# A change to a kernel

A Trainium2 kernel in raw Bass. Each change is traced through the code before it is run; then its result is given, and at the end why.

## The inputs

The reference program's inputs, by name, type and shape:

~~~text
L0_attn_x: float32 [4, 1024, 256]
L0_attn_qkv_w: float32 [768, 256]
L0_attn_qkv_b: float32 [768]
L0_attn_proj_w: float32 [256, 256]
L0_attn_proj_b: float32 [256]
L0_ffn_centroids: float32 [8, 256]
L0_ffn_ln_g: float32 [8, 256]
L0_ffn_ln_b: float32 [8, 256]
L0_ffn_w1: float32 [8, 1024, 256]
L0_ffn_b1: float32 [8, 1024]
L0_ffn_w2: float32 [8, 256, 1024]
L0_ffn_b2: float32 [8, 256]
~~~

## The kernel

This version passes the check below. Parts that the changes do not touch are left out, as marked.

~~~python
import concourse.bass as bass
from concourse import mybir
from contextlib import ExitStack
F32 = mybir.dt.float32
BF16 = mybir.dt.bfloat16
I32 = mybir.dt.int32
U32 = mybir.dt.uint32
ALU = mybir.AluOpType
ACT = mybir.ActivationFunctionType
AX = mybir.AxisListType
P = 128
BATCH, SEQ, DIM = 4, 1024, 256
HEADS, HD = 16, 16
NTOK = BATCH * SEQ
NT = NTOK // P
DC = DIM // P
NE, FF = 8, 1024
FC = FF // P
QH = 4
# ... lines 20 to 22 left out
QW = 512
NSPLIT = 3
SROWS = 6 * HD
RS = 3
MROWS = 3
NEG = -1.0e30
EPS = 1e-5
# ... lines 30 to 37 stand in the diff
EARLY = 5
C_ID, C_MASK, C_LT, C_IOTA, C_RIOTA, C_IOTAP, C_BLK, C_SLOT, C_ID32, C_TRI, C_END = (
    0, 128, 256, 384, 392, 400, 401, 433, 472, 504, 568)
class Step:
    def __init__(self, const, reg=None, unroll=1):
        self.const, self.reg, self.unroll = const, reg, unroll
    def __add__(self, k):
        return Step(self.const + k, self.reg, self.unroll)
    def value(self):
        return self.const if self.reg is None else self.reg * self.unroll + self.const
    def within(self, total):
        return self.reg is not None or 0 <= self.const < total
    def ring(self, n):
        assert self.reg is None or self.unroll % n == 0
        return self.const % n
# ... lines 53 to 61 left out
def wait(eng, sem, step, per=1, plus=0, alone=None):
    if step.reg is None:
        if per * step.const + plus > 0:
            eng.wait_ge(sem, per * step.const + plus)
    else:
        assert per * step.const + plus > 0
        eng.wait_ge(sem, step.reg * (per * step.unroll) + (per * step.const + plus))
        if alone is not None:
            eng.sem_inc(alone, 1)
def wait_dma(eng, sems, step, count=1, alone=None):
    n = len(sems)
    slot = step.ring(n)
    if step.reg is None:
        eng.wait_ge(sems[slot], 16 * count * (step.const // n + 1))
    else:
        eng.wait_ge(sems[slot], step.reg * (16 * count * step.unroll // n) + 16 * count * (step.const // n + 1))
        if alone is not None:
            eng.sem_inc(alone, 1)
def program(nc, x, w_qkv, b_qkv, w_proj, b_proj, cent, w_exp, cols, b2, consts, rope, out):
    ctx = ExitStack()
    with ctx:
        def sem(name):
            return ctx.enter_context(nc.semaphore(name))
# ... lines 85 to 91 stand in the diff
        w1b = arena[:, NE * W2C:NE * W2C + 2 * W1C].rearrange("p (r n) -> p r n", r=2)
        v_all = arena[:, late:late + NT * DIM].rearrange("p (t n) -> p t n", t=NT)
        spare = late + NT * DIM
        cst = ctx.enter_context(nc.sbuf_tensor("cst", [P, C_END], F32))
        ident = cst[:, C_ID:C_ID + P]
        eps = ctx.enter_context(nc.sbuf_tensor("eps", [P, 1], F32))[:, :]
        slot_tab = ctx.enter_context(nc.sbuf_tensor("slot_tab", [1, 2, NSLOT], I32))
# ... lines 99 to 104 stand in the diff
        bp = ctx.enter_context(nc.sbuf_tensor("b_proj", [1, DIM], F32))
        bpp = ctx.enter_context(nc.sbuf_tensor("b_proj_parts", [1, NSPLIT, DIM], BF16))
        bp3 = ctx.enter_context(nc.sbuf_tensor("b_proj_rows", [NSPLIT, DIM], BF16))
        ones3 = ctx.enter_context(nc.sbuf_tensor("ones_rows", [NSPLIT, P], BF16))
        ct = ctx.enter_context(nc.sbuf_tensor("centroids", [P, DC, NE], F32))
# ... lines 110 to 113 left out
        def load_w1(sp, S):
            e = sp.value_load(slot_tab[0:1, 0, bass.ds(S.value(), 1)], min_val=0, max_val=NE - 1)
            sp.dma_start(w1b[:, S.ring(2), :],
                         w_exp[bass.ds(e, 1), :, 0:W1C].rearrange("a p n -> (a p) n")).then_inc(s_w1[S.ring(2)], 16)
        def load_first(sp):
            sp.dma_start(bp[:, :], b_proj.partition_broadcast(1)).then_inc(s_bl, 16)
# ... lines 120 to 125 left out
        def split_bias(pool):
            pool.memset(ones3[:, :], 1.0).then_inc(s_bs, 1)
            pool.wait_ge(s_bl, 16)
            for j in range(NSPLIT - 1):
# ... lines 130 to 132 left out
                pool.tensor_tensor(bpp[:, NSPLIT - 1, :] if last else bp[:, :], bp[:, :], bpp[:, j, :],
                                   ALU.subtract).then_inc(s_bs, 1)
                pool.wait_ge(s_bs, 3 + 2 * j)
        with nc.sbuf_tensor("q_stack", [SROWS + MROWS, RS, QH, SEQ], BF16) as qs, \
                nc.sbuf_tensor("k_stack", [SROWS + MROWS, RS, QH, SEQ], BF16) as ks:
            s_stk = [sem(f"stack_loaded{i}") for i in range(RS)]
            s_st = [s for i in range(2) for s in [sem(f"parts_stored{i}")] * 2]
            phase_project(nc, x, w_qkv, b_qkv, consts, rope, parts_d, arena, v_all, cst, ident, eps,
                          qs, ks, s_stk, s_st, s_cst, started, gate)
            phase_attention(nc, w_exp, s_w, parts_d, v_all, arena, spare, cst, ident, qs, ks, s_stk, s_st,
# ... lines 143 to 151 stand in the diff
    def put(stack, at, width, kind, part):
        sp.dma_start(stack[at:at + HD * width:width, r, :, :],
                     parts_d[kind, part, rows, toks].rearrange("(h d) n -> d h n", d=HD)).then_inc(s_stk[r], 16)
    for at, width, qp in ((0, 3, 0), (3 * HD, 2, 1), (5 * HD, 1, 2)):
        for j in range(width):
            put(qs, at + j, width, 0, qp)
            put(ks, at + j, width, 1, j)
def phase_project(nc, x, w_qkv, b_qkv, consts, rope, parts_d, arena, v_all, cst, ident, eps,
                  qs, ks, s_stk, s_st, s_cst, started, gate):
    with ExitStack() as ctx:
        def sb(name, shape, dt=F32):
            return ctx.enter_context(nc.sbuf_tensor("A_" + name, shape, dt))
        def ps(name, shape, dt=F32):
            return ctx.enter_context(nc.psum_tensor("A_" + name, shape, dt))
        def sem(name):
            return ctx.enter_context(nc.semaphore("A_" + name))
        R = 4
        place = [0]
# ... lines 170 to 186 left out
        st = sb("st", [P, R, 6])
        mv = sb("mv", [P, R, 2])
        sd = sb("sd", [P, R, 3])
        ps_z = [ps(f"ps_z{i}", [P, DC * P]) for i in range(2)]
# ... lines 191 to 193 left out
        s_x = [sem(f"x_loaded{i}") for i in range(R)]
# ... lines 195 to 198 left out
        s_bs = sem("bn_stats")
        s_rs = sem("reciprocal")
        s_nb = sem("shift")
        s_z = sem("z_ready")
        s_tz = sem("z_transposed")
# ... lines 204 to 206 left out
        s_v = sem("v_biased")
# ... lines 208 to 399 left out
def phase_attention(nc, w_exp, s_w, parts_d, v_all, arena, spare, cst, ident, qs, ks, s_stk, s_st,
                    load_first, load_bias_rows, split_bias, gate):
    with ExitStack() as ctx:
        def sb(name, shape, dt=F32):
            return ctx.enter_context(nc.sbuf_tensor("B_" + name, shape, dt))
        def ps(name, shape, dt=F32):
            return ctx.enter_context(nc.psum_tensor("B_" + name, shape, dt))
        def sem(name):
            return ctx.enter_context(nc.semaphore("B_" + name))
        R = RS
# ... lines 410 to 412 left out
        scale = float(HD) ** -0.5
# ... lines 414 to 441 left out
        s_rc = sem("reciprocal")
        subs = [(c, kb, max(0, kb - 4 * c) * P) for c in range(2) for kb in range(4 * c + 4)]
        diag = [i for i, (c, kb, _) in enumerate(subs) if kb >= 4 * c]
        ends = [max(i for i, s in enumerate(subs) if s[0] == c) for c in range(2)]
        assert len(subs) == SUB
        order = (7, 3, 6, 0, 5, 1, 4, 2)
# ... lines 448 to 451 left out
        for at in range(0, NBLK, 4):
# ... lines 453 to 458 left out
        queue = iter(range(UNITS))
# ... lines 460 to 479 left out
        def wait_full(eng, i, item, alone=None):
            wait(eng, s_full, i, ITEMS, number(i, item) + 1, alone)
        def wait_free(eng, i, item, alone=None):
# ... lines 483 to 489 left out
        with nc.Block() as block:
# ... lines 491 to 613 left out
            def _(pe):
                pe.wait_ge(s_ones, 2)
                def put_item(i, k, slot):
                    for item in [e[2] for e in plan if e[0] == k and e[1] == slot]:
# ... lines 618 to 633 left out
                        else:
# ... lines 635 to 646 left out
                            mm.then_inc(s_full, 1)
# ... lines 648 to 655 left out
                def pv(Q, s):
# ... lines 657 to 668 left out
                    mm.then_inc(s_pv, 1)
                def emit(i):
                    for k in range(SUB):
# ... lines 672 to 676 left out
                        put_item(i, k, 0)
                        if QV.within(NQ):
                            pv(QV, sv)
                        if Q.within(NQ):
# ... lines 681 to 687 stand in the diff
            return ctx.enter_context(nc.sbuf_tensor("C_" + name, shape, dt))
        def ps(name, shape, dt=F32):
            return ctx.enter_context(nc.psum_tensor("C_" + name, shape, dt))
# ... lines 691 to 703 stand in the diff
        top = sb("top", [P, 2, 3, G])
        ge = sb("ge", [P, G, NE])
        pick = sb("pick", [P, G, NE])
        pm = sb("pm", [P, G])
        hot = sb("hot", [P, 2, G + 1, NE], BF16)
        rank = sb("rank", [P, G, NE])
        mine = sb("mine", [P, G, NE])
        posf = sb("posf", [P, G])
        posi = sb("posi", [P, 2, G], I32)
        seen = sb("seen", [P, NE])
        lt = sb("lt", [P, 2, P], BF16)
# ... lines 715 to 734 stand in the diff
        s_cc = sem("centroids_centred")
        s_pad0 = sem("pad_row_ready")
        s_to = sem("o_transposed")
        s_ot = sem("oT_ready")
        s_pj = sem("projected")
        s_x2 = sem("x2")
        s_bn = sem("bn_stats")
        s_v = sem("variance")
        s_d1 = sem("sqrt1")
        s_c1 = sem("first_scale_chain")
        s_c2 = sem("second_scale_chain")
        s_d2 = sem("sqrt2")
        s_sb = sem("scales_and_shifts")
        s_zz = sem("zz_ready")
        s_tl = sem("tail_ready")
        s_tz = sem("x2_transposed")
        s_zt = sem("xT_ready")
        s_af = sem("affinity")
        s_tp = sem("top_chain")
        s_hot = sem("one_hot")
        s_ta = sem("top_scaled")
        s_ex = sem("exp")
        s_al = sem("alpha_chain")
        s_rk = sem("rank_products")
        s_rc = sem("rank_chain")
# ... lines 760 to 799 stand in the diff
                pool.memset(padrow[:, :], 0.0).then_inc(s_pad0, 1)
                pool.wait_ge(s_pad0, 1)
# ... lines 802 to 831 stand in the diff
                    if t < NT:
                        act.wait_ge(s_to, t + 1)
                        if t >= R:
                            act.wait_ge(s_pj, t + 1 - R)
                        act.activation(oT[:, t % R, :, :].rearrange("p c n -> p (c n)"), ps_o[t % 2][:, :], ACT.Copy).then_inc(s_ot, 1)
                    t = n - 1
                    if 0 <= t < NT:
                        act.wait_ge(s_tz, t + 1)
# ... lines 840 to 996 stand in the diff
                pe.wait_ge(s_b3, 16 * NSPLIT)
                for n in range(-2, NT + 5):
                    t = n + 1
                    if 0 <= t < NT:
                        pe.wait_ge(s_ot, t + 1)
                        if t >= 2:
                            pe.wait_ge(s_x2, t - 1)
                        pe.matmul(ps_p[t % 2][:, :], ones3[:, :], bp3[:, :], start=True, stop=False)
                        for c in range(DC):
                            mm = pe.matmul(ps_p[t % 2][:, :], oT[:, t % R, c, :], wp[:, c, :], start=False, stop=(c == DC - 1))
                        mm.then_inc(s_pj, 1)
                    t = n + 2
                    if t < NT:
                        if t >= 2:
                            pe.wait_ge(s_ot, t - 1)
                        for c in range(DC):
                            mm = pe.transpose(ps_o[t % 2][:, c * P:(c + 1) * P], v_all[:, t, c * P:(c + 1) * P], ident)
                        mm.then_inc(s_to, 1)
                    if n == -1:
                        pe.wait_ge(s_ones, 1)
# ... lines 1017 to 1052 stand in the diff
        def ps(name, shape, dt=F32):
            return ctx.enter_context(nc.psum_tensor("D_" + name, shape, dt))
# ... lines 1055 to 1062 stand in the diff
        res = sb("res", [P, 2, DIM])
# ... lines 1064 to 1070 stand in the diff
        s_r = [sem(f"relu{i}") for i in range(2)]
        s_m2 = sem("outputs")
        s_y = sem("y")
        s_res = sem("result")
        s_out = [sem(f"out_stored{i}") for i in range(RD)]
        def steps(eng, emit):
            run_steps(eng, emit, -1, 4, NSLOT - 3, NSLOT + 1, RD)
        def expert(eng, S):
            return eng.value_load(slot_tab[0:1, 0, bass.ds(S.value(), 1)], min_val=0, max_val=NE - 1)
# ... lines 1080 to 1099 stand in the diff
                        load_w1(sp, S)
                steps(sp, emit)
            @block.gpsimd
            def _(pool):
                def emit(n):
                    S = n + -1
                    if S.within(NSLOT):
                        wait(pool, s_res, S, 1, 1, alone=gate)
                        pool.indirect_dma_start(out, bass.IndirectOffsetOnAxis(ap=rows[:, S.ring(RD), 2 * DIM + 1:PAYW].bitcast(U32), axis=0),
                                                res[:, S.ring(2), :], None, bounds_check=NTOK - 1, oob_is_err=False).then_inc(s_out[S.ring(RD)], 16)
                steps(pool, emit)
                for i in range(RD):
                    pool.wait_ge(s_out[i], 16 * ((NSLOT + RD - 1 - i) // RD))
            @block.scalar
            def _(act):
                def emit(n):
                    S = n
                    if S.within(NSLOT):
# ... lines 1118 to 1120 left out
                        for c in range(HC):
                            act.activation(hr[:, S.ring(2), c, :], ps_h[0][:, c, :], ACT.Relu,
                                           bias=col[:, bass.ds(e, 1), 2 * DC + c]).then_inc(s_r[0], 1)
                    S = n + 1
                    if S.within(NSLOT):
# ... lines 1126 to 1128 left out
                        for c in range(DC):
                            act.activation(xT[:, S.ring(2), c, :], ps_x[:, c, :], ACT.Identity,
                                           bias=col[:, bass.ds(e1, 1), DC + c], scale=col[:, bass.ds(e1, 1), c]).then_inc(s_xt, 1)
                steps(act, emit)
            @block.vector
            def _(dve):
                def emit(n):
                    S = n
                    if S.within(NSLOT):
# ... lines 1138 to 1140 left out
                        for c in range(HC, FC):
                            dve.tensor_scalar(hr[:, S.ring(2), c, :], ps_h[1][:, c - HC, :], col[:, bass.ds(e, 1), 2 * DC + c], 0.0,
                                              ALU.add, ALU.max).then_inc(s_r[1], 1)
                    S = n + -1
                    if S.within(NSLOT):
# ... lines 1146 to 1148 left out
                        dve.tensor_tensor(y[:, S.ring(2), :], ps_y[S.ring(2)][:, :], b2r[:, bass.ds(e * DIM, DIM)], ALU.add).then_inc(s_y, 1)
# ... lines 1150 to 1158 left out
            def _(pe):
                def emit(n):
                    S = n
                    if S.within(NSLOT):
# ... lines 1163 to 1165 left out
                        for f in range(FC):
# ... lines 1167 to 1172 left out
                            if f % HC == HC - 1:
                                mm.then_inc(s_m1[f // HC], 1)
                    S = n + 1
                    if S.within(NSLOT):
                        wait_dma(pe, s_rl, S)
# ... lines 1178 to 1180 left out
                        mm.then_inc(s_tx, 1)
                    S = n + -1
                    if S.within(NSLOT):
# ... lines 1184 to 1191 left out
                        mm.then_inc(s_m2, 1)
                steps(pe, emit)
def kernel(**inputs):
# ... lines 1195 to 1201 left out
    consts = np.zeros((P, C_END), np.float32)
    p = np.arange(P)
    consts[:, C_ID:C_ID + P] = np.eye(P)
    consts[:, C_MASK:C_MASK + P] = np.where(p[None, :] > p[:, None], np.float32(NEG), np.float32(0))
    consts[:, C_LT:C_LT + P] = p[:, None] < p[None, :]
    consts[:, C_IOTA:C_IOTA + NE] = np.arange(NE)
    consts[:, C_RIOTA:C_RIOTA + NE] = NE - np.arange(NE)
    consts[:, C_IOTAP] = (NTOK + p).astype(np.int32).view(np.float32)
    consts[:, C_BLK:C_BLK + NT] = P * np.arange(NT)
    consts[:, C_SLOT:C_SLOT + NSLOT] = np.arange(NSLOT)
    consts[:, C_ID32:C_ID32 + NT] = (P * np.arange(NT)[None, :] + p[:, None]).astype(np.int32).view(np.float32)
    consts[:, C_TRI:C_TRI + NE * NE] = np.tril(np.ones((NE, NE))).reshape(1, -1)
    half = HD // 2
    freqs = (np.float32(1.0) / np.float32(10000.0) ** (np.arange(half, dtype=np.float32) / np.float32(half))).astype(np.float32)
    angles = np.arange(SEQ, dtype=np.float32)[:, None] * freqs[None, :]
    cos, sin = np.cos(angles), np.sin(angles)
    rope = np.concatenate([cos, cos, -sin, sin], axis=1).astype(np.float32)
    def per_feature(name):
# ... lines 1220 to 1239 left out
~~~

## The check

Each version is built for the chip and then run in the instruction-level simulator with its race detector on. The run must end, and the outputs must be finite and agree with the reference within bounds. A version can fail by a data race, a semaphore race, a deadlock, NaN or inf, wrong values, a read of memory that it has not written, or a refusal by the build. The simulator fills memory that was never written with NaN and refuses most reads of bytes that still belong to an earlier tile. The race detector takes semaphore waits and drains, with what follows from them, as order. Queue order serves between TensorE's matmuls and transposes, except in the row-tile case below; on another engine it does not order a compute instruction's write after an earlier compute instruction's read, whatever the distance. It also counts as data races, when nothing orders them, two engines on one PSUM bank and 32-partition quadrant, reads included; two matmuls from different row tiles of one tiling mode into one bank and quadrant; and two Pool instructions in which different Q7 cores both read or both write the same 16 partitions, the cores being counted from each operand's start partition. A wait on an engine's compute instruction covers its earlier compute instructions. Most reads of SBUF or PSUM bytes last written under another tensor's name are refused, padding included.

## Change 1, to the kernel above

~~~diff
--- before.py
+++ after.py
@@ -30,8 +30,9 @@
 NSLOT = (NTOK + NE * (P - 1)) // P
 REGION = NTOK + P
 DUMMY_ROW = NE * REGION
-ND = NSLOT - NT
 G = KB
+GROUPS = (8, 8, 8, 4, 4)
+RD = 4
 PAYW = 2 * DIM + 2
 W1C, W2C = DC * FF, FC * DIM
 WCOLS = W1C + W2C
@@ -85,7 +86,7 @@
         def dram(name, shape, dt):
             return nc.dram_tensor(name, shape, dt, kind="Internal").ap()
         parts_d = dram("qk_parts", [2, NSPLIT, DIM, NTOK], BF16)
-        pay_d = dram("payload", [DUMMY_ROW + ND * P, PAYW], F32)
+        pay_d = dram("payload", [DUMMY_ROW + P, PAYW], F32)
         arena = ctx.enter_context(nc.sbuf_tensor("arena", [P, NE * WCOLS], F32))
         late = EARLY * WCOLS
         w2s = arena[:, 0:NE * W2C]
@@ -99,6 +100,7 @@
         s_cst = sem("consts_loaded")
         s_w = sem("second_weights_loaded")
         s_w1 = [sem(f"first_weights_loaded{i}") for i in range(2)]
+        s_rl = [sem(f"rows_loaded{i}") for i in range(RD)]
         started = sem("started")
         gate = sem("passed")
         wp = ctx.enter_context(nc.sbuf_tensor("w_proj", [P, DC, DIM], F32))
@@ -143,9 +145,13 @@
                             load_first, load_bias_rows, split_bias, gate)
         col = ctx.enter_context(nc.sbuf_tensor("ffn_columns", [P, NE, 2 * DC + FC], F32))
         b2r = ctx.enter_context(nc.sbuf_tensor("ffn_bias2", [P, NE * DIM], F32))
-        phase_route(nc, x, pay_d, load_w1, cols, b2, cst, ident, eps, slot_tab, col, b2r,
+        rows = ctx.enter_context(nc.sbuf_tensor("rows", [P, RD, PAYW], F32))
+        def load_rows(sp, S):
+            at = sp.value_load(slot_tab[0:1, 1, bass.ds(S.value(), 1)], min_val=0, max_val=DUMMY_ROW)
+            sp.dma_start(rows[:, S.ring(RD), :], pay_d[bass.ds(at, P), :]).then_inc(s_rl[S.ring(RD)], 16)
+        phase_route(nc, x, pay_d, load_w1, load_rows, cols, b2, cst, ident, eps, slot_tab, col, b2r,
                     wp, bp3, ones3, ct, v_all, [arena[:, at:at + G * DIM] for at in (late - 2 * G * DIM, late - G * DIM, spare, spare + G * DIM)], s_wl, s_b3)
-        phase_ffn(nc, pay_d, w2s, w1b, s_w1, load_w1, ident, slot_tab, col, b2r, out, gate)
+        phase_ffn(nc, rows, s_rl, w2s, w1b, s_w1, load_w1, load_rows, ident, slot_tab, col, b2r, out, gate)
 def load_stack(sp, Q, qs, ks, parts_d, s_stk):
     r, q = Q.ring(RS), Q.value()
     rows, toks = bass.ds((q % QB) * (QH * HD), QH * HD), bass.ds((q // QB) * SEQ, SEQ)
@@ -681,7 +687,7 @@
                             scores(Q, s, 3)
                         put_item(i, k, 1)
                 steps(pe, emit)
-def phase_route(nc, x, pay_d, load_w1, cols, b2, cst, ident, eps, slot_tab, col, b2r,
+def phase_route(nc, x, pay_d, load_w1, load_rows, cols, b2, cst, ident, eps, slot_tab, col, b2r,
                 wp, bp3, ones3, ct, v_all, free, s_wl, s_b3):
     with ExitStack() as ctx:
         def sb(name, shape, dt=F32):
@@ -691,13 +697,16 @@
         def sem(name):
             return ctx.enter_context(nc.semaphore("C_" + name))
         R = 4
-        NG = NT // G
-        HG = G // 2
+        NG = len(GROUPS)
         LAST = NG - 1
+        starts = [sum(GROUPS[:g]) for g in range(NG + 1)]
+        group_of = [g for g in range(NG) for _ in range(GROUPS[g])]
+        RP = 2 * G
+        assert starts[NG] == NT
         xx = [a.rearrange("p (t n) -> p t n", t=G) for a in free]
         oT = sb("oT", [P, R, DC, P])
         xT = sb("xT", [P, R, DC, P])
-        pay = sb("pay", [P, 2, G, PAYW])
+        pay = sb("pay", [P, RP, PAYW])
         st = sb("st", [P, R, 6])
         mv = sb("mv", [P, 2, G, 2])
         sd = sb("sd", [P, 2, 10, G])
@@ -715,20 +724,21 @@
         ones = sb("ones", [P, P])
         ctc = sb("centred", [P, DC, NE])
         padrow = sb("padrow", [P, PAYW])
-        padi = sb("padi", [1, NE], I32)
         cnt = sb("cnt", [1, NE])
         more = sb("more", [1, NE, NT])
-        ns = sb("ns", [1, 3, NE])
+        ns = sb("ns", [1, 2, NE])
+        step = sb("step", [1, 2, NE])
+        ends = sb("ends", [1, NE + 1])
         tri = sb("tri", [1, NE, NE])
         tab = sb("tab", [1, NSLOT, NE])
-        tab2 = sb("tab2", [1, NSLOT, NE])
-        es = sb("es", [1, 2, NSLOT])
+        tab2 = sb("tab2", [1, 2, NSLOT, NE])
+        es = sb("es", [1, 4, NSLOT])
         ps_o = [ps(f"ps_o{i}", [P, DC * P]) for i in range(2)]
         ps_p = [ps(f"ps_p{i}", [P, DIM]) for i in range(2)]
         ps_z = ps("ps_z", [P, DC * P])
         ps_a = [ps(f"ps_a{i}", [P, G, NE]) for i in range(2)]
         ps_k = ps("ps_k", [P, G + 1, NE])
-        s_x = [sem(f"x_loaded{i}") for i in range(2 * NG)]
+        s_x = [sem(f"x_loaded{i}") for i in range(2 * NT // G)]
         s_pre = sem("preset")
         s_ones = sem("ones_preset")
         s_cs = sem("centroid_sums")
@@ -760,40 +770,46 @@
         s_sn = sem("seen")
         s_ps = sem("position")
         s_id = sem("token_numbers")
-        s_sc = [sem(f"scattered{i}") for i in range(2)]
-        s_pi = sem("pad_rows_found")
+        s_sc = [sem(f"scattered{i}") for i in range(NG)]
         s_end = sem("table_chain")
         s_tab = sem("slot_table")
-        s_pad = sem("pads_written")
-        s_dum = sem("dummy_rows_written_and_ffn_loaded")
-        def tile(t):
-            return t // G % 2, t % G
+        s_pad = sem("pad_rows_written")
+        s_fl = sem("ffn_loaded")
+        def place(t):
+            g = group_of[t]
+            return g, g % 2, t - starts[g]
+        def pay_free(eng, t):
+            if t >= RP:
+                eng.wait_ge(s_sc[group_of[t - RP]], 16 * GROUPS[group_of[t - RP]])
+        pace = [min(2, 1 + g // 2) for g in range(NG)]
+        copied_at = [starts[group_of[t] + 1] + 4 + (t - starts[group_of[t]]) // pace[group_of[t]] for t in range(starts[LAST])]
+        assert copied_at == sorted(copied_at)
+        def after(n, m):
+            return [g for g in range(NG) if starts[g + 1] + m == n]
         with nc.Block() as block:
             @block.sync
             def _(sp):
-                def load_x(g):
-                    for h in range(2):
-                        row = (g * G + h * HG) * P
-                        sp.dma_start(xx[g][:, h * HG:(h + 1) * HG, :],
-                                     x[row:row + HG * P, :].rearrange("(t p) n -> p t n", p=P)).then_inc(s_x[g * 2 + h], 16)
+                for h in range(2 * NT // G):
+                    row = h * G // 2 * P
+                    sp.dma_start(xx[h // 2][:, h % 2 * G // 2:(h % 2 + 1) * G // 2, :],
+                                 x[row:row + G // 2 * P, :].rearrange("(t p) n -> p t n", p=P)).then_inc(s_x[h], 16)
+                sp.dma_start(col[:, :, :], cols).then_inc(s_fl, 16)
+                sp.dma_start(b2r[:, :], b2.partition_broadcast(P)).then_inc(s_fl, 16)
+                sp.wait_ge(s_pad0, 2)
+                for e in range(NE + 1):
+                    sp.dma_start(pay_d[e * REGION:e * REGION + P, :], padrow[:, :]).then_inc(s_pad, 16)
+                sp.wait_ge(s_fl, 32)
+                sp.wait_ge(s_pad, 16 * (NE + 1))
+                sp.wait_ge(s_tab, 2)
+                sp.wait_ge(s_zz, 2 * G)
+                sp.wait_ge(s_tl, 2 * G)
+                sp.wait_ge(s_tz, 2 * G)
+                load_w1(sp, Step(0))
                 for g in range(NG):
-                    load_x(g)
-                sp.dma_start(col[:, :, :], cols).then_inc(s_dum, 16)
-                sp.dma_start(b2r[:, :], b2.partition_broadcast(P)).then_inc(s_dum, 16)
-                sp.wait_ge(s_pad0, 2)
-                for k in range(ND):
-                    sp.dma_start(pay_d[DUMMY_ROW + k * P:DUMMY_ROW + (k + 1) * P, :], padrow[:, :]).then_inc(s_dum, 16)
-                sp.wait_ge(s_pi, 1)
-                for e in range(NE):
-                    at = sp.value_load(padi[0:1, e:e + 1], min_val=0, max_val=DUMMY_ROW - P)
-                    sp.dma_start(pay_d[bass.ds(at, P), :], padrow[:, :]).then_inc(s_pad, 16)
-                sp.wait_ge(s_tab, 2)
-                sp.wait_ge(s_zz, NT // 2)
-                sp.wait_ge(s_tl, NT // 2)
-                sp.wait_ge(s_tz, NT // 2)
-                load_w1(sp, Step(0))
-                sp.wait_ge(s_dum, 16 * (2 + ND))
-                sp.wait_ge(s_pad, 16 * NE)
+                    sp.wait_ge(s_sc[g], 16 * GROUPS[g])
+                for S in range(2):
+                    load_rows(sp, Step(S))
+                load_w1(sp, Step(1))
             @block.gpsimd
             def _(pool):
                 pool.memset(ones[:, :], 1.0).then_inc(s_ones, 1)
@@ -802,30 +818,27 @@
                 pool.tensor_copy(padrow[:, 2 * DIM + 1:PAYW].bitcast(I32),
                                  cst[:, C_IOTAP:C_IOTAP + 1].bitcast(I32)).then_inc(s_pad0, 1)
                 for g in range(NG):
-                    if g >= 2:
-                        pool.wait_ge(s_sc[g % 2], 16 * G * (g // 2))
-                    pool.tensor_copy(pay[:, g % 2, :, 2 * DIM + 1].bitcast(I32),
-                                     cst[:, C_ID32 + g * G:C_ID32 + (g + 1) * G].bitcast(I32)).then_inc(s_id, 1)
+                    for t in (starts[g], starts[g + 1] - 1):
+                        pay_free(pool, t)
+                    at = starts[g] % RP
+                    pool.tensor_copy(pay[:, at:at + GROUPS[g], 2 * DIM + 1].bitcast(I32),
+                                     cst[:, C_ID32 + starts[g]:C_ID32 + starts[g + 1]].bitcast(I32)).then_inc(s_id, 1)
                     pool.wait_ge(s_id, g + 1)
                     pool.wait_ge(s_ps, g + 1)
                     pool.wait_ge(s_al, 2 * (g + 1))
-                    for i in range(G):
-                        t = g * G + i
+                    for t in range(starts[g], starts[g + 1]):
+                        i = t - starts[g]
                         pool.wait_ge(s_zz, t + 1)
                         pool.wait_ge(s_tl, t + 1)
                         pool.indirect_dma_start(pay_d[:, :], bass.IndirectOffsetOnAxis(ap=posi[:, g % 2, i:i + 1].bitcast(U32), axis=0),
-                                                pay[:, g % 2, i, :], None).then_inc(s_sc[g % 2], 16)
-                for i in range(2):
-                    pool.wait_ge(s_sc[i], 16 * NT // 2)
+                                                pay[:, t % RP, :], None).then_inc(s_sc[g], 16)
             @block.scalar
             def _(act):
                 def scaled(t):
-                    r, i = tile(t)
-                    g = t // G
+                    g, r, i = place(t)
                     act.wait_ge(s_sb, 4 * (g + 1))
-                    if g >= 2:
-                        act.wait_ge(s_sc[r], 16 * G * (g // 2))
-                    act.activation(pay[:, r, i, 0:DIM], xx[g][:, i, :], ACT.Identity, bias=sd[:, r, 6, i:i + 1],
+                    pay_free(act, t)
+                    act.activation(pay[:, t % RP, 0:DIM], xx[t // G][:, t % G, :], ACT.Identity, bias=sd[:, r, 6, i:i + 1],
                                    scale=sd[:, r, 5, i:i + 1]).then_inc(s_zz, 1)
                 for n in range(-2, NT + 5):
                     t = n + 2
@@ -840,157 +853,166 @@
                         if t >= R:
                             act.wait_ge(s_af, t + 1 - R)
                         act.activation(xT[:, t % R, :, :].rearrange("p c n -> p (c n)"), ps_z[:, :], ACT.Copy).then_inc(s_zt, 1)
-                    g, m = n // G - 1, n % G
-                    r = g % 2
-                    if g >= 0 and m == 0:
-                        act.wait_ge(s_v, G * (g + 1))
-                        act.activation(sd[:, r, 0, :], mv[:, r, :, 1], ACT.Sqrt, bias=eps).then_inc(s_d1, 1)
-                    if g >= 0 and m == 2:
+                    for g in after(n, 0):
+                        r, k = g % 2, GROUPS[g]
+                        act.wait_ge(s_v, starts[g + 1])
+                        act.activation(sd[:, r, 0, 0:k], mv[:, r, 0:k, 1], ACT.Sqrt, bias=eps).then_inc(s_d1, 1)
+                    for g in after(n, 2):
+                        r, k = g % 2, GROUPS[g]
                         act.wait_ge(s_c1, 3 * (g + 1))
-                        act.activation(sd[:, r, 4, :], sd[:, r, 3, :], ACT.Sqrt, bias=eps).then_inc(s_d2, 1)
-                    if g >= 0 and m == 4:
+                        act.activation(sd[:, r, 4, 0:k], sd[:, r, 3, 0:k], ACT.Sqrt, bias=eps).then_inc(s_d2, 1)
+                    for g in after(n, 4):
+                        r, k = g % 2, GROUPS[g]
                         act.wait_ge(s_ta, g + 1)
-                        act.activation(top[:, r, 2, :], top[:, r, 1, :], ACT.Exp, scale=-1.0).then_inc(s_ex, 1)
-                    t = n - G - 4
-                    if 0 <= t < LAST * G:
+                        act.activation(top[:, r, 2, 0:k], top[:, r, 1, 0:k], ACT.Exp, scale=-1.0).then_inc(s_ex, 1)
+                    for t in [t for t in range(starts[LAST]) if copied_at[t] == n]:
                         scaled(t)
-                for t in range(LAST * G, NT):
+                for t in range(starts[LAST], NT):
                     scaled(t)
             @block.vector
             def _(dve):
                 dve.tensor_copy(lt[:, 0, :], cst[:, C_LT:C_LT + P]).then_inc(s_pre, 1)
                 dve.memset(lt[:, 1, :], 1.0).then_inc(s_pre, 1)
-                dve.tensor_scalar(seen[:, :], cst[:, C_IOTA:C_IOTA + NE], float(REGION), None, ALU.mult).then_inc(s_pre, 1)
-                dve.memset(hot[:, :, G, :], 0.0).then_inc(s_pre, 1)
+                dve.tensor_scalar(seen[:, :], cst[:, C_IOTA:C_IOTA + NE], float(REGION), float(P), ALU.mult, ALU.add).then_inc(s_pre, 1)
+                dve.memset(hot[:, :, :, :], 0.0).then_inc(s_pre, 1)
+                dve.memset(ends[:, NE:NE + 1], float(DUMMY_ROW)).then_inc(s_pre, 1)
                 dve.wait_ge(s_cs, 1)
                 dve.scalar_tensor_tensor(out=ctc[:, :, :], in0=ps_k[:, 0, :].unsqueeze(1).to_broadcast([P, DC, NE]),
                                          scalar=-1.0 / DIM, in1=ct[:, :, :], op0=ALU.mult, op1=ALU.add).then_inc(s_cc, 1)
-                riota = cst[:, C_RIOTA:C_RIOTA + NE].unsqueeze(1).to_broadcast([P, G, NE])
-                def over_experts(ap):
-                    return ap.unsqueeze(2).to_broadcast([P, G, NE])
                 def first_scale(g):
-                    r = g % 2
+                    r, k = g % 2, GROUPS[g]
                     dve.wait_ge(s_d1, g + 1)
                     if g >= 2:
-                        dve.wait_ge(s_zz, G * (g - 1))
-                    dve.reciprocal(sd[:, r, 1, :], sd[:, r, 0, :]).then_inc(s_c1, 1)
+                        dve.wait_ge(s_zz, starts[g - 1])
+                    dve.reciprocal(sd[:, r, 1, 0:k], sd[:, r, 0, 0:k]).then_inc(s_c1, 1)
                     dve.wait_ge(s_c1, 3 * g + 1)
-                    dve.tensor_tensor(sd[:, r, 2, :], sd[:, r, 1, :], sd[:, r, 1, :], ALU.mult).then_inc(s_c1, 1)
+                    dve.tensor_tensor(sd[:, r, 2, 0:k], sd[:, r, 1, 0:k], sd[:, r, 1, 0:k], ALU.mult).then_inc(s_c1, 1)
                     dve.wait_ge(s_c1, 3 * g + 2)
-                    dve.tensor_tensor(sd[:, r, 3, :], sd[:, r, 2, :], mv[:, r, :, 1], ALU.mult).then_inc(s_c1, 1)
+                    dve.tensor_tensor(sd[:, r, 3, 0:k], sd[:, r, 2, 0:k], mv[:, r, 0:k, 1], ALU.mult).then_inc(s_c1, 1)
                 def second_scale(g):
-                    r = g % 2
-                    dve.tensor_scalar(sd[:, r, 7, :], sd[:, r, 1, :], 1.0, None, ALU.add).then_inc(s_sb, 1)
-                    dve.scalar_tensor_tensor(out=sd[:, r, 8, :], in0=mv[:, r, :, 0], scalar=-1.0, in1=sd[:, r, 1, :],
+                    r, k = g % 2, GROUPS[g]
+                    dve.tensor_scalar(sd[:, r, 7, 0:k], sd[:, r, 1, 0:k], 1.0, None, ALU.add).then_inc(s_sb, 1)
+                    dve.scalar_tensor_tensor(out=sd[:, r, 8, 0:k], in0=mv[:, r, 0:k, 0], scalar=-1.0, in1=sd[:, r, 1, 0:k],
                                              op0=ALU.mult, op1=ALU.mult).then_inc(s_sb, 1)
-                    dve.tensor_tensor(top[:, r, 1, :], top[:, r, 0, :], sd[:, r, 1, :], ALU.mult).then_inc(s_ta, 1)
+                    dve.tensor_tensor(top[:, r, 1, 0:k], top[:, r, 0, 0:k], sd[:, r, 1, 0:k], ALU.mult).then_inc(s_ta, 1)
                     dve.wait_ge(s_d2, g + 1)
-                    dve.reciprocal(sd[:, r, 9, :], sd[:, r, 4, :]).then_inc(s_c2, 1)
+                    dve.reciprocal(sd[:, r, 9, 0:k], sd[:, r, 4, 0:k]).then_inc(s_c2, 1)
                     dve.wait_ge(s_c2, g + 1)
-                    dve.tensor_tensor(sd[:, r, 5, :], sd[:, r, 9, :], sd[:, r, 1, :], ALU.mult).then_inc(s_sb, 1)
+                    dve.tensor_tensor(sd[:, r, 5, 0:k], sd[:, r, 9, 0:k], sd[:, r, 1, 0:k], ALU.mult).then_inc(s_sb, 1)
                     dve.wait_ge(s_sb, 4 * g + 3)
-                    dve.scalar_tensor_tensor(out=sd[:, r, 6, :], in0=mv[:, r, :, 0], scalar=-1.0, in1=sd[:, r, 5, :],
+                    dve.scalar_tensor_tensor(out=sd[:, r, 6, 0:k], in0=mv[:, r, 0:k, 0], scalar=-1.0, in1=sd[:, r, 5, 0:k],
                                              op0=ALU.mult, op1=ALU.mult).then_inc(s_sb, 1)
                 def one_hot(g):
-                    r = g % 2
-                    dve.wait_ge(s_af, G * (g + 1))
-                    dve.tensor_reduce(top[:, r, 0, :], ps_a[r][:, :, :], AX.X, ALU.max).then_inc(s_tp, 1)
+                    r, k = g % 2, GROUPS[g]
+                    riota = cst[:, C_RIOTA:C_RIOTA + NE].unsqueeze(1).to_broadcast([P, k, NE])
+                    def over_experts(ap):
+                        return ap.unsqueeze(2).to_broadcast([P, k, NE])
+                    dve.wait_ge(s_af, starts[g + 1])
+                    dve.tensor_reduce(top[:, r, 0, 0:k], ps_a[r][:, 0:k, :], AX.X, ALU.max).then_inc(s_tp, 1)
                     dve.wait_ge(s_tp, 4 * g + 1)
-                    dve.tensor_tensor(ge[:, :, :], ps_a[r][:, :, :], over_experts(top[:, r, 0, :]), ALU.is_ge).then_inc(s_tp, 1)
+                    dve.tensor_tensor(ge[:, 0:k, :], ps_a[r][:, 0:k, :], over_experts(top[:, r, 0, 0:k]), ALU.is_ge).then_inc(s_tp, 1)
                     dve.wait_ge(s_tp, 4 * g + 2)
-                    dve.tensor_tensor(pick[:, :, :], ge[:, :, :], riota, ALU.mult).then_inc(s_tp, 1)
+                    dve.tensor_tensor(pick[:, 0:k, :], ge[:, 0:k, :], riota, ALU.mult).then_inc(s_tp, 1)
                     dve.wait_ge(s_tp, 4 * g + 3)
-                    dve.tensor_reduce(pm[:, :], pick[:, :, :], AX.X, ALU.max).then_inc(s_tp, 1)
+                    dve.tensor_reduce(pm[:, 0:k], pick[:, 0:k, :], AX.X, ALU.max).then_inc(s_tp, 1)
                     dve.wait_ge(s_tp, 4 * g + 4)
-                    dve.tensor_tensor(hot[:, r, 0:G, :], riota, over_experts(pm[:, :]), ALU.is_equal).then_inc(s_hot, 1)
+                    dve.tensor_tensor(hot[:, r, 0:k, :], riota, over_experts(pm[:, 0:k]), ALU.is_equal).then_inc(s_hot, 1)
                 def positions(g):
-                    r = g % 2
+                    r, k = g % 2, GROUPS[g]
                     dve.wait_ge(s_rk, g + 1)
                     dve.wait_ge(s_sn, g)
-                    dve.tensor_tensor(rank[:, :, :], ps_k[:, 0:G, :], seen[:, :].unsqueeze(1).to_broadcast([P, G, NE]),
+                    dve.tensor_tensor(rank[:, 0:k, :], ps_k[:, 0:k, :], seen[:, :].unsqueeze(1).to_broadcast([P, k, NE]),
                                       ALU.add).then_inc(s_rc, 1)
                     dve.wait_ge(s_rc, 3 * g + 1)
                     dve.tensor_tensor(seen[:, :], ps_k[:, G, :], seen[:, :], ALU.add).then_inc(s_sn, 1)
-                    dve.tensor_tensor(mine[:, :, :], rank[:, :, :], hot[:, r, 0:G, :], ALU.mult).then_inc(s_rc, 1)
+                    dve.tensor_tensor(mine[:, 0:k, :], rank[:, 0:k, :], hot[:, r, 0:k, :], ALU.mult).then_inc(s_rc, 1)
+                    dve.wait_ge(s_rc, 3 * g + 2)
+                    dve.tensor_reduce(posf[:, 0:k], mine[:, 0:k, :], AX.X, ALU.add).then_inc(s_rc, 1)
                     dve.wait_ge(s_ex, g + 1)
-                    dve.tensor_scalar(top[:, r, 0, :], top[:, r, 2, :], 1.0, None, ALU.add).then_inc(s_al, 1)
-                    dve.wait_ge(s_rc, 3 * g + 2)
-                    dve.tensor_reduce(posf[:, :], mine[:, :, :], AX.X, ALU.add).then_inc(s_rc, 1)
+                    dve.tensor_scalar(top[:, r, 0, 0:k], top[:, r, 2, 0:k], 1.0, None, ALU.add).then_inc(s_al, 1)
+                    dve.wait_ge(s_rc, 3 * g + 3)
+                    if g >= 2:
+                        dve.wait_ge(s_sc[g - 2], 16 * GROUPS[g - 2])
+                    dve.tensor_copy(posi[:, r, 0:k], posf[:, 0:k]).then_inc(s_ps, 1)
+                    for t in (starts[g], starts[g + 1] - 1):
+                        pay_free(dve, t)
                     dve.wait_ge(s_al, 2 * g + 1)
-                    if g >= 2:
-                        dve.wait_ge(s_sc[r], 16 * G * (g // 2))
-                    dve.reciprocal(pay[:, r, :, 2 * DIM], top[:, r, 0, :]).then_inc(s_al, 1)
-                    dve.wait_ge(s_rc, 3 * g + 3)
-                    dve.tensor_copy(posi[:, r, :], posf[:, :]).then_inc(s_ps, 1)
+                    at = starts[g] % RP
+                    dve.reciprocal(pay[:, at:at + k, 2 * DIM], top[:, r, 0, 0:k]).then_inc(s_al, 1)
                 def tail(t):
-                    r, i = tile(t)
-                    g = t // G
+                    g, r, i = place(t)
                     dve.wait_ge(s_sb, 4 * (g + 1))
-                    if g >= 2:
-                        dve.wait_ge(s_sc[r], 16 * G * (g // 2))
-                    dve.tensor_scalar(pay[:, r, i, DIM:2 * DIM], xx[g][:, i, :], sd[:, r, 7, i:i + 1], sd[:, r, 8, i:i + 1],
+                    pay_free(dve, t)
+                    dve.tensor_scalar(pay[:, t % RP, DIM:2 * DIM], xx[t // G][:, t % G, :], sd[:, r, 7, i:i + 1], sd[:, r, 8, i:i + 1],
                                       ALU.mult, ALU.add).then_inc(s_tl, 1)
                 for n in range(NT + 6):
-                    r, i = tile(n)
-                    g, m = n // G - 1, n % G
                     if n < NT:
                         dve.wait_ge(s_pj, n + 1)
-                        dve.wait_ge(s_x[n // HG], 16)
-                        dve.tensor_tensor(xx[n // G][:, i, :], ps_p[n % 2][:, :], xx[n // G][:, i, :], ALU.add).then_inc(s_x2, 1)
-                    if g >= 0 and m == 1:
+                        dve.wait_ge(s_x[2 * n // G], 16)
+                        dve.tensor_tensor(xx[n // G][:, n % G, :], ps_p[n % 2][:, :], xx[n // G][:, n % G, :], ALU.add).then_inc(s_x2, 1)
+                    for g in after(n, 1):
                         first_scale(g)
-                    if g >= 0 and m == 2:
+                    for g in after(n, 2):
                         one_hot(g)
                     if n < NT:
                         dve.wait_ge(s_x2, n + 1)
-                        dve.bn_stats(st[:, n % R, :], xx[n // G][:, i, :]).then_inc(s_bn, 1)
-                    if g >= 0 and m == 3:
+                        dve.bn_stats(st[:, n % R, :], xx[n // G][:, n % G, :]).then_inc(s_bn, 1)
+                    for g in after(n, 3):
                         second_scale(g)
-                    if g >= 0 and m == 5:
+                    for g in after(n, 5):
                         positions(g)
-                    t = n - G - 4
-                    if 0 <= t < LAST * G:
+                    for t in [t for t in range(starts[LAST]) if copied_at[t] == n]:
                         tail(t)
                     if n < NT:
+                        g, r, i = place(n)
                         dve.wait_ge(s_bn, n + 1)
                         dve.bn_aggr(mv[:, r, i, :], st[:, n % R, :]).then_inc(s_v, 1)
+                tails = iter(range(starts[LAST], NT))
+                def next_tail():
+                    for t in [next(tails, None)]:
+                        if t is not None:
+                            tail(t)
                 dve.wait_ge(s_sn, NG)
-                dve.tensor_copy(padi[:, :], seen[0:1, :]).then_inc(s_pi, 1)
+                dve.tensor_scalar(ends[:, 0:NE], seen[0:1, :], -float(P), None, ALU.add).then_inc(s_end, 1)
                 dve.scalar_tensor_tensor(out=cnt[:, :], in0=cst[0:1, C_IOTA:C_IOTA + NE], scalar=-float(REGION), in1=seen[0:1, :],
                                          op0=ALU.mult, op1=ALU.add).then_inc(s_end, 1)
-                tail(LAST * G)
-                dve.wait_ge(s_end, 1)
+                next_tail()
+                dve.wait_ge(s_end, 2)
                 dve.tensor_tensor(more[:, :, :], cnt[:, :].unsqueeze(2).to_broadcast([1, NE, NT]),
                                   cst[0:1, C_BLK:C_BLK + NT].unsqueeze(1).to_broadcast([1, NE, NT]), ALU.is_gt).then_inc(s_end, 1)
-                tail(LAST * G + 1)
-                dve.wait_ge(s_end, 2)
+                dve.tensor_tensor(step[:, 1, :], ends[:, 1:NE + 1], ends[:, 0:NE], ALU.subtract).then_inc(s_end, 1)
+                next_tail()
+                dve.wait_ge(s_end, 4)
                 dve.tensor_reduce(ns[:, 0, :], more[:, :, :], AX.X, ALU.add).then_inc(s_end, 1)
-                tail(LAST * G + 2)
-                dve.wait_ge(s_end, 3)
+                next_tail()
+                dve.wait_ge(s_end, 5)
                 dve.tensor_tensor(tri[:, :, :], ns[:, 0, :].unsqueeze(1).to_broadcast([1, NE, NE]),
                                   cst[0:1, C_TRI:C_TRI + NE * NE].rearrange("p (a b) -> p a b", a=NE), ALU.mult).then_inc(s_end, 1)
-                dve.tensor_scalar(ns[:, 2, :], ns[:, 0, :], -float(P), float(REGION), ALU.mult, ALU.add).then_inc(s_end, 1)
-                dve.wait_ge(s_end, 5)
+                dve.tensor_scalar(step[:, 0, :], ns[:, 0, :], -float(P), float(REGION), ALU.mult, ALU.add).then_inc(s_end, 1)
+                next_tail()
+                dve.wait_ge(s_end, 6)
                 dve.tensor_reduce(ns[:, 1, :], tri[:, :, :], AX.X, ALU.add).then_inc(s_end, 1)
-                tail(LAST * G + 3)
-                dve.wait_ge(s_end, 6)
+                for t in tails:
+                    tail(t)
+                dve.wait_ge(s_end, 8)
                 slots = cst[0:1, C_SLOT:C_SLOT + NSLOT]
                 dve.tensor_tensor(tab[:, :, :], slots.unsqueeze(2).to_broadcast([1, NSLOT, NE]),
                                   ns[:, 1, :].unsqueeze(1).to_broadcast([1, NSLOT, NE]), ALU.is_ge).then_inc(s_end, 1)
-                tail(LAST * G + 4)
-                dve.wait_ge(s_end, 7)
+                dve.wait_ge(s_end, 9)
                 dve.tensor_reduce(es[:, 0, :], tab[:, :, :], AX.X, ALU.add).then_inc(s_end, 1)
-                dve.tensor_tensor(tab2[:, :, :], tab[:, :, :], ns[:, 2, :].unsqueeze(1).to_broadcast([1, NSLOT, NE]), ALU.mult).then_inc(s_end, 1)
-                dve.wait_ge(s_end, 8)
+                for j in range(2):
+                    dve.tensor_tensor(tab2[:, j, :, :], tab[:, :, :], step[:, j, :].unsqueeze(1).to_broadcast([1, NSLOT, NE]),
+                                      ALU.mult).then_inc(s_end, 1)
+                dve.wait_ge(s_end, 10)
                 dve.tensor_scalar(slot_tab[:, 0, :], es[:, 0, :], float(NE - 1), None, ALU.min).then_inc(s_tab, 1)
-                dve.wait_ge(s_end, 9)
-                dve.tensor_reduce(es[:, 1, :], tab2[:, :, :], AX.X, ALU.add).then_inc(s_end, 1)
-                tail(LAST * G + 5)
-                dve.wait_ge(s_end, 10)
-                dve.scalar_tensor_tensor(out=slot_tab[:, 1, :], in0=slots, scalar=float(P), in1=es[:, 1, :],
-                                         op0=ALU.mult, op1=ALU.add).then_inc(s_tab, 1)
-                tail(LAST * G + 6)
-                tail(LAST * G + 7)
+                dve.wait_ge(s_end, 12)
+                dve.tensor_reduce(es[:, 1:3, :], tab2[:, :, :, :], AX.X, ALU.add).then_inc(s_end, 1)
+                dve.wait_ge(s_end, 13)
+                dve.scalar_tensor_tensor(out=es[:, 3, :], in0=slots, scalar=float(P), in1=es[:, 1, :],
+                                         op0=ALU.mult, op1=ALU.add).then_inc(s_end, 1)
+                dve.wait_ge(s_end, 14)
+                dve.scalar_tensor_tensor(out=slot_tab[:, 1, :], in0=es[:, 2, :], scalar=ends[:, 0:1], in1=es[:, 3, :],
+                                         op0=ALU.add, op1=ALU.min).then_inc(s_tab, 1)
             @block.tensor
             def _(pe):
                 pe.wait_ge(s_wl, 32)
@@ -1017,36 +1039,35 @@
                         for c in range(DC):
                             mm = pe.matmul(ps_k[:, 0, :], ones[:, :], ct[:, c, :], start=(c == 0), stop=(c == DC - 1))
                         mm.then_inc(s_cs, 1)
-                        pe.wait_ge(s_pre, 4)
+                        pe.wait_ge(s_pre, 5)
                         pe.wait_ge(s_cc, 1)
                     t = n - 1
                     if 0 <= t < NT:
-                        r, i = tile(t)
                         pe.wait_ge(s_x2, t + 1)
                         pe.wait_ge(s_zt, t)
                         for c in range(DC):
-                            mm = pe.transpose(ps_z[:, c * P:(c + 1) * P], xx[t // G][:, i, c * P:(c + 1) * P], ident)
+                            mm = pe.transpose(ps_z[:, c * P:(c + 1) * P], xx[t // G][:, t % G, c * P:(c + 1) * P], ident)
                         mm.then_inc(s_tz, 1)
                     t = n - 2
                     if 0 <= t < NT:
-                        r, i = tile(t)
+                        g, r, i = place(t)
                         pe.wait_ge(s_zt, t + 1)
-                        if t // G >= 2:
-                            pe.wait_ge(s_hot, t // G - 1)
+                        if g >= 2:
+                            pe.wait_ge(s_hot, g - 1)
                         for c in range(DC):
                             mm = pe.matmul(ps_a[r][:, i, :], xT[:, t % R, c, :], ctc[:, c, :], start=(c == 0), stop=(c == DC - 1))
                         mm.then_inc(s_af, 1)
-                    g, m = n // G - 1, n % G
-                    if g >= 0 and m == 4:
+                    for g in after(n, 4):
+                        k = GROUPS[g]
                         pe.wait_ge(s_hot, g + 1)
                         pe.wait_ge(s_sn, g)
                         every = hot[:, g % 2, :, :]
                         pe.matmul(ps_k[:, :, :], lt[:, 0, :], every, start=True, stop=False)
-                        for i in range(G):
+                        for i in range(k):
                             mm = pe.matmul(ps_k[:, i + 1:G + 1, :], lt[:, 1, :],
-                                           every[:, i, :].unsqueeze(1).to_broadcast([P, G - i, NE]), start=False, stop=(i == G - 1))
+                                           every[:, i, :].unsqueeze(1).to_broadcast([P, G - i, NE]), start=False, stop=(i == k - 1))
                         mm.then_inc(s_rk, 1)
-def phase_ffn(nc, pay_d, w2s, w1b, s_w1, load_w1, ident, slot_tab, col, b2r, out, gate):
+def phase_ffn(nc, rows, s_rl, w2s, w1b, s_w1, load_w1, load_rows, ident, slot_tab, col, b2r, out, gate):
     with ExitStack() as ctx:
         def sb(name, shape, dt=F32):
             return ctx.enter_context(nc.sbuf_tensor("D_" + name, shape, dt))
@@ -1055,8 +1076,6 @@
         def sem(name):
             return ctx.enter_context(nc.semaphore("D_" + name))
         HC = FC // 2
-        RD = 4
-        rows = sb("rows", [P, RD, PAYW])
         xT = sb("xT", [P, 2, DC, P])
         hr = sb("hr", [P, 2, FC, P])
         y = sb("y", [P, 2, DIM])
@@ -1064,7 +1083,6 @@
         ps_x = ps("ps_x", [P, DC, P])
         ps_h = [ps(f"ps_h{i}", [P, HC, P]) for i in range(2)]
         ps_y = [ps(f"ps_y{i}", [P, DIM]) for i in range(2)]
-        s_rl = [sem(f"rows_loaded{i}") for i in range(RD)]
         s_tx = sem("zz_transposed")
         s_xt = sem("xT_ready")
         s_m1 = [sem(f"hidden{i}") for i in range(2)]
@@ -1080,20 +1098,14 @@
         with nc.Block() as block:
             @block.sync
             def _(sp):
-                def row(S):
-                    return sp.value_load(slot_tab[0:1, 1, bass.ds(S.value(), 1)], min_val=0, max_val=DUMMY_ROW + (ND - 1) * P)
-                def load_rows(S):
+                def rows_of(S):
                     if S.within(NSLOT):
-                        at = row(S)
                         if S.reg is not None or S.const >= RD:
                             wait_dma(sp, s_out, S + -RD, alone=gate)
-                        sp.dma_start(rows[:, S.ring(RD), :], pay_d[bass.ds(at, P), :]).then_inc(s_rl[S.ring(RD)], 16)
-                for S in range(2):
-                    load_rows(Step(S))
-                load_w1(sp, Step(1))
+                        load_rows(sp, S)
                 def emit(n):
                     if n.reg is not None or n.const >= 0:
-                        load_rows(n + 2)
+                        rows_of(n + 2)
                     S = n + 2
                     if S.within(NSLOT) and (S.reg is not None or S.const >= 2):
                         wait(sp, s_m1[1], n, 1, 1, alone=gate)
~~~

### Trace

1. The diff, hunk by hunk.
 - Constants: `ND` goes; `GROUPS = (8, 8, 8, 4, 4)` and `RD = 4` come in. `NSLOT` stays.
 - `pay_d` becomes `DUMMY_ROW + P` rows.
 - `s_rl`, `rows` and `load_rows` move to the outer scope.
 - Route buffers: `pay` becomes a 16-slot ring; `step` and `ends` are added; `tab2`, `es` and `ns` are reshaped.
 - Semaphores: `s_sc` is one per group; `s_pi` and `s_dum` go, `s_fl` comes. Helpers `place`, `pay_free`, `copied_at`, `after` are added.
 - Sync: nine fixed pad writes, later waits, early row loads.
 - Pool, Scalar, Vector and Tensor: indexing by group; `seen` starts at `REGION*e + P`; the table chain is rewritten.
 - FFN: receives `rows` and `s_rl`.

2. Group arithmetic. `starts` = 0, 8, 16, 24, 28, 32 and G = 8. `pace` = 1, 1, 2, 2, 2. `copied_at` gives 12..19, 20..27, then 28,28,...,31,31, then 32,32,33,33, which is sorted. The last group's stages reach n = 36 on Scalar and Tensor (ranges end at 36) and n = 37 on Vector (ends at 37). All are reached.

3. Is a `pay` slot overwritten while its scatter reads it? Tile 16 takes slot 0 and waits `s_sc[0]` at 128. Tiles 24..31 take slots 8..15 and wait `s_sc[1]` at 128. Vector's tail, Scalar's copy, Pool's ids and the reciprocal all call `pay_free`. `posi` half r waits `s_sc[g-2]`. Closed by these waits.

4. Could those waits form a cycle? `positions(4)` at n = 37 waits `s_sc[2]`, which needs `s_zz` and `s_tl` at 24; both are issued at n = 31. `first_scale(4)` at n = 33 waits `s_zz` at 24, again n = 31. Group 2's copies wait `s_sc[0]`, whose inputs end at n = 19. There is no cycle.

5. Short groups and stale `hot` rows. Group 3 uses r = 1 and k = 4, so `hot[:, 1, 4:8, :]` still holds group 1's one-hots. The first product covers all columns, but `positions` reads only `ps_k[:, 0:k, :]` and column G. Column G gets zero from the memset row plus the ones-products for i = 0..3. The count is right and the stale columns are unread.

6. Other double buffers. `ps_a[0]` for group 4 waits `s_hot` at 3, after group 2's last read. `mv[:, 0]` is rewritten at n = 28, after the wait on `s_bn` at 29, which covers `second_scale(2)` at n = 27. `sd` row 1 for group 4 is guarded by `s_zz`. All are ordered.

7. `s_end` counts: ends 1, cnt 2, more 3, step1 4, ns0 5, tri 6, step0 7, ns1 8, tab 9, es0 10, tab2 11 and 12, es1/es2 13, es3 14. Waits 2, 4, 5, 6, 8, 9, 10, 12, 13, 14 precede the matching reads. `ends[NE]` comes from a preset that later waits on the same engine cover.

8. Space. `rows` (8224 B) now coexists with the route tensors. The printed outer tensors sum to 155,900 B: arena 131,072, cst 2272, b2r 8192, rows 8224, and the small ones. The printed route tensors sum to 52,604 B, `pay` being 32,896 of them. The total is 208,504 B against about 208 KiB (the Trainium skill's SBUF page gives that as usable after the descriptor scratch). That leaves about 4,300 B before padding; lines 110 to 113 are left out, so the sum settles no refusal but points to a fit.

9. Weights and early row loads. `xx[0]` and `xx[1]` occupy the two `w1b` slots (elements 16384 and 18432 onward). Sync waits 16 on `s_zz`, `s_tl` and `s_tz` before `load_w1(sp, Step(0))`. `load_rows` follows full waits on every `s_sc[g]`, `s_pad` and `s_tab`, as a DMA reading another's bytes must. Closed.

10. Values in the slot table. Does `cnt` still hold the number of tokens? `seen` now starts at `float(REGION), float(P), ALU.mult, ALU.add`, so after all groups it is REGION·e + 128 + c. `ends` subtracts `-float(P)`, giving REGION·e + c. The `cnt` line is unchanged: `scalar=-float(REGION), in1=seen[0:1, :]`, so it yields c + 128. Nothing later subtracts 128.

11. Follow it. `more` compares c + 128 with 0, 128, 256, ... For c = 0 it counts 1; for c = 100, 2; for c = 200, 3. So `ns` is ceil(c/128) + 1. The table row is min(ends, es3), with es3 = REGION·e + 128k. For c = 200: k = 0 gives the pad rows alone; k = 1 gives base + 128, tokens 0..127; k = 2 gives base + 200, tokens 72..199. Rows are covered, but every expert spends one slot on pads only.

12. Does `NSLOT` allow it? `NSLOT` = (4096 + 8·127)//128 = 5112//128 = 39. The sum of ceil(c/128) over eight experts is at least 32, so the total of `ns` is at least 40 (unless a count passes 31 blocks and the cap bites). A spread near 512 tokens an expert gives about 36 + 8 = 44. Slots 39 and up do not exist. They belong to the last expert, or to those just before it, so its last tiles are never loaded. With 44, five slots are lost, about all of expert 7's tokens.

13. What do the lost tokens leave? `out` is written only by `indirect_dma_start(out, ...)` per slot. Nothing printed presets `out`, so those rows stay as the simulator fills them, with NaN. Only an odd spread would escape.

14. A second place: the overlapping last tile. In step 11, tokens 72..127 go to `out` from two slots. Pool waits `s_res` only, not the previous `s_out`, and the Trainium skill's DMA page says nothing orders two DMAs across engines. The values are equal. Whether the detector follows the indirect rows is not in the printed lines, so this race is possible while step 12 is near certain.

15. Weighing. Buffers, counts and waits hold. The stale `cnt` overruns 39 slots on every schedule and leaves output rows unwritten, so NaN in the output is forecast. The overlapping scatters (a data race) rank second, and plain wrong values third if the output buffer starts finite.

Verdict before the run: it produces NaN or inf (chance of passing: 6 in 100).

### Result

The version failed with a data race.

~~~text
RaceCondition: Single-core race (core 0)
WRITE(out) without proper synchronization with prior op WRITE(out) that updates D_out_stored3 to 16, but this WRITE only waited on D_out_stored3 >= 0. Both are SDMA packets (numbered per (queue, engine) ring, over the whole run, in the order their producers registered them): prior is packet #43 on SWDGE queue 0 (qPoolDynamic) engine 11; current is packet #44 on SWDGE queue 0 (qPoolDynamic) engine 0: different SDMA engines of one queue, and nothing but a waited semaphore orders packets across engines. Remedy: wait the earlier DMA's semaphore before issuing the later one, or keep every packet of [cut]
Prior Instruction I-8550 :  PL DMACopy out=[dt.float32@out_set:[[256, 4096], [1, 256]]] in=[dt.float32@D_res_set+256:[[512, 128], [1, 256]], dt.uint32@rows_set+2055:[[2056, 128], [1, 1]], R[Pool_val_4095_8548]] queue=qPoolDynamic mode=Copy oob_is_err=False cce_op=AluOpType.bypass single_packet=False ant_dge_precooked=False  update:S[D_out_stored3]+=16
Current Instruction I-8557 :  PL DMACopy out=[dt.float32@out_set:[[256, 4096], [1, 256]]] in=[dt.float32@D_res_set:[[512, 128], [1, 256]], dt.uint32@rows_set+513:[[2056, 128], [1, 1]], R[Pool_val_4095_8555]] queue=qPoolDynamic mode=Copy oob_is_err=False cce_op=AluOpType.bypass single_packet=False ant_dge_precooked=False  update:S[D_out_stored0]+=16
~~~

## Trying a fix

Step 14 found this race: rows slots 3 and 0 (offsets 2055, 513) and res slots 1 and 0 identify S=3 and S=4, whose scatters share tokens across engines 11 and 0. Steps 10-12's surplus tile also needs mending. Tiles aligned to each expert's end supply uniqueness.

~~~diff
--- before.py
+++ after.py
@@ -728,10 +728,10 @@
         more = sb("more", [1, NE, NT])
         ns = sb("ns", [1, 2, NE])
-        step = sb("step", [1, 2, NE])
+        step = sb("step", [1, NE])
         ends = sb("ends", [1, NE + 1])
         tri = sb("tri", [1, NE, NE])
         tab = sb("tab", [1, NSLOT, NE])
-        tab2 = sb("tab2", [1, 2, NSLOT, NE])
-        es = sb("es", [1, 4, NSLOT])
+        tab2 = sb("tab2", [1, NSLOT, NE])
+        es = sb("es", [1, 3, NSLOT])
         ps_o = [ps(f"ps_o{i}", [P, DC * P]) for i in range(2)]
         ps_p = [ps(f"ps_p{i}", [P, DIM]) for i in range(2)]
@@ -975,5 +975,6 @@
                 dve.wait_ge(s_sn, NG)
                 dve.tensor_scalar(ends[:, 0:NE], seen[0:1, :], -float(P), None, ALU.add).then_inc(s_end, 1)
-                dve.scalar_tensor_tensor(out=cnt[:, :], in0=cst[0:1, C_IOTA:C_IOTA + NE], scalar=-float(REGION), in1=seen[0:1, :],
+                dve.wait_ge(s_end, 1)
+                dve.scalar_tensor_tensor(out=cnt[:, :], in0=cst[0:1, C_IOTA:C_IOTA + NE], scalar=-float(REGION), in1=ends[:, 0:NE],
                                          op0=ALU.mult, op1=ALU.add).then_inc(s_end, 1)
                 next_tail()
@@ -981,37 +982,36 @@
                 dve.tensor_tensor(more[:, :, :], cnt[:, :].unsqueeze(2).to_broadcast([1, NE, NT]),
                                   cst[0:1, C_BLK:C_BLK + NT].unsqueeze(1).to_broadcast([1, NE, NT]), ALU.is_gt).then_inc(s_end, 1)
-                dve.tensor_tensor(step[:, 1, :], ends[:, 1:NE + 1], ends[:, 0:NE], ALU.subtract).then_inc(s_end, 1)
+                next_tail()
+                dve.wait_ge(s_end, 3)
+                dve.tensor_reduce(ns[:, 0, :], more[:, :, :], AX.X, ALU.add).then_inc(s_end, 1)
                 next_tail()
                 dve.wait_ge(s_end, 4)
-                dve.tensor_reduce(ns[:, 0, :], more[:, :, :], AX.X, ALU.add).then_inc(s_end, 1)
+                dve.tensor_tensor(tri[:, :, :], ns[:, 0, :].unsqueeze(1).to_broadcast([1, NE, NE]),
+                                  cst[0:1, C_TRI:C_TRI + NE * NE].rearrange("p (a b) -> p a b", a=NE), ALU.mult).then_inc(s_end, 1)
                 next_tail()
                 dve.wait_ge(s_end, 5)
-                dve.tensor_tensor(tri[:, :, :], ns[:, 0, :].unsqueeze(1).to_broadcast([1, NE, NE]),
-                                  cst[0:1, C_TRI:C_TRI + NE * NE].rearrange("p (a b) -> p a b", a=NE), ALU.mult).then_inc(s_end, 1)
-                dve.tensor_scalar(step[:, 0, :], ns[:, 0, :], -float(P), float(REGION), ALU.mult, ALU.add).then_inc(s_end, 1)
-                next_tail()
-                dve.wait_ge(s_end, 6)
                 dve.tensor_reduce(ns[:, 1, :], tri[:, :, :], AX.X, ALU.add).then_inc(s_end, 1)
                 for t in tails:
                     tail(t)
-                dve.wait_ge(s_end, 8)
+                dve.wait_ge(s_end, 6)
                 slots = cst[0:1, C_SLOT:C_SLOT + NSLOT]
                 dve.tensor_tensor(tab[:, :, :], slots.unsqueeze(2).to_broadcast([1, NSLOT, NE]),
                                   ns[:, 1, :].unsqueeze(1).to_broadcast([1, NSLOT, NE]), ALU.is_ge).then_inc(s_end, 1)
+                dve.scalar_tensor_tensor(out=ends[:, 0:NE], in0=ns[:, 1, :], scalar=-float(P), in1=seen[0:1, :],
+                                         op0=ALU.mult, op1=ALU.add).then_inc(s_end, 1)
+                dve.wait_ge(s_end, 8)
+                dve.tensor_tensor(step[:, :], ends[:, 1:NE + 1], ends[:, 0:NE], ALU.subtract).then_inc(s_end, 1)
+                dve.tensor_reduce(es[:, 0, :], tab[:, :, :], AX.X, ALU.add).then_inc(s_end, 1)
                 dve.wait_ge(s_end, 9)
-                dve.tensor_reduce(es[:, 0, :], tab[:, :, :], AX.X, ALU.add).then_inc(s_end, 1)
-                for j in range(2):
-                    dve.tensor_tensor(tab2[:, j, :, :], tab[:, :, :], step[:, j, :].unsqueeze(1).to_broadcast([1, NSLOT, NE]),
-                                      ALU.mult).then_inc(s_end, 1)
+                dve.tensor_tensor(tab2[:, :, :], tab[:, :, :], step[:, :].unsqueeze(1).to_broadcast([1, NSLOT, NE]), ALU.mult).then_inc(s_end, 1)
                 dve.wait_ge(s_end, 10)
                 dve.tensor_scalar(slot_tab[:, 0, :], es[:, 0, :], float(NE - 1), None, ALU.min).then_inc(s_tab, 1)
+                dve.wait_ge(s_end, 11)
+                dve.tensor_reduce(es[:, 1, :], tab2[:, :, :], AX.X, ALU.add).then_inc(s_end, 1)
                 dve.wait_ge(s_end, 12)
-                dve.tensor_reduce(es[:, 1:3, :], tab2[:, :, :, :], AX.X, ALU.add).then_inc(s_end, 1)
+                dve.scalar_tensor_tensor(out=es[:, 2, :], in0=slots, scalar=float(P), in1=es[:, 1, :],
+                                         op0=ALU.mult, op1=ALU.add).then_inc(s_end, 1)
                 dve.wait_ge(s_end, 13)
-                dve.scalar_tensor_tensor(out=es[:, 3, :], in0=slots, scalar=float(P), in1=es[:, 1, :],
-                                         op0=ALU.mult, op1=ALU.add).then_inc(s_end, 1)
-                dve.wait_ge(s_end, 14)
-                dve.scalar_tensor_tensor(out=slot_tab[:, 1, :], in0=es[:, 2, :], scalar=ends[:, 0:1], in1=es[:, 3, :],
-                                         op0=ALU.add, op1=ALU.min).then_inc(s_tab, 1)
+                dve.tensor_scalar(slot_tab[:, 1, :], es[:, 2, :], ends[:, 0:1], float(DUMMY_ROW), ALU.add, ALU.min).then_inc(s_tab, 1)
             @block.tensor
             def _(pe):
~~~

Each expert's tiles now end at its last token, and only its first tile takes pad rows, which the bounds check drops. No token repeats, 39 slots suffice, and unused slots clamp to DUMMY_ROW. For c = 200 the starts are 72 and 200. The chain signals s_end 13 times and needs less space. The main risk is a wrong count in the rewritten chain or a later fault that the race hid, such as one in the left-out FFN lines. Chance of passing: 87 in 100.

The patched version passed the check.

The pass confirms that the version with disjoint tiles and the corrected count clears the check; no chip ran it. The patch cures the race by taking the overlap away, so the scatters need no new order. It gives up the `ALU.min` overlap of an expert's last tile, but keeps the fixed pad writes and early row loads. The `cnt` hunk mends the count of steps 10 to 12, and no run tested it alone. It needs the new starts beside it: with the old starts REGION·e + 128k, k = 0 to ceil(c/128) - 1 would end before an expert's last tokens.

## Why change 1 failed

The rule, in the message and in the Trainium skill's DMA page, is that only a waited completion semaphore orders DMAs across engines. Before the change, blocks started at `float(P)` times the slot plus an expert offset and never overlapped, and the bounds check dropped pad indices. For this pair both writes carry one token's result, so a chip would likely store equal bytes (not run); the objection is the checker's.

The trace in hindsight. Step 14 found the pair but called it only "possible", because "Whether the detector follows the indirect rows is not in the printed lines". The check counts unordered accesses as races, and step 11's tokens 72..127, which two tiles hold, already showed the overlap. The kernel above gives a clue as well: its neighbouring scatters into `out` are just as unordered and it passes, so the check must tell the indexed rows apart. Step 15's "Buffers, counts and waits hold" was false for the waits: with overlapping tiles, nothing made Pool wait for the previous scatter. Step 15 then ranked by certainty and forgot time: the race is met between scatters in mid-loop, while a lost slot shows only when the outputs are compared.

Steps 10 to 12 stand as arithmetic. `cnt` is 128 too large, `more` counts one block extra, and short of the cap the total is at least 40 against 39 slots. The extra block is also the one at which `ALU.min` takes `ends`: for k below ceil(c/128), 128k is less than c, so the overlap comes from the two together. The failing run stopped earlier, so that effect was not seen. The patched version lacks it: `cnt` is taken from `ends[:, 0:NE]`, which gives back ceil(c/128). The NaN in step 13 rests on the check's statement that never-written memory is filled with NaN, and no run showed it.

To carry over. When a change lets a tail block overlap its neighbour instead of being padded, check every unchanged scatter driven by those rows: either semaphore waits or drains, with what follows from them, order it after the completion of each earlier scatter that stores the same rows, even if both write equal values, or the stored rows must be made disjoint.
